# A change to a kernel

A Trainium2 kernel in raw Bass. Each change is traced through the code before it is run; then its result is given, and at the end why.

## The inputs

From the reference program:

~~~python
kernel_name = 'mk_adaln_d2_jaxref_r8_3e0628'
~~~

The reference program's inputs, by name, type and shape:

~~~text
L0_attn_x: float32 [8, 512, 128]
L0_attn_w: float32 [128]
L0_attn_u: float32 [128]
L0_attn_time_mix_k: float32 [1, 1, 128]
L0_attn_time_mix_v: float32 [1, 1, 128]
L0_attn_time_mix_r: float32 [1, 1, 128]
L0_attn_Wk: float32 [128, 128]
L0_attn_Wv: float32 [128, 128]
L0_attn_Wr: float32 [128, 128]
L0_attn_Wo: float32 [128, 128]
L0_ffn_weight: float32 [128, 128]
L0_ffn_bias: float32 [128]
L0_c: float32 [8, 128]
L0_wmod: float32 [128, 768]
L1_attn_w_cq: float32 [128, 96]
L1_attn_g_qnorm: float32 [96]
L1_attn_w_dq_nope: float32 [96, 512]
L1_attn_w_dq_rope: float32 [96, 1024]
L1_attn_w_ckv: float32 [128, 32]
L1_attn_g_kvnorm: float32 [32]
L1_attn_w_dk_nope: float32 [32, 512]
L1_attn_w_dv: float32 [32, 512]
L1_attn_w_krope: float32 [128, 64]
L1_attn_w_imp: float32 [128, 1]
L1_attn_w_selk: float32 [128, 1536]
L1_attn_w_selv: float32 [128, 512]
L1_attn_w_wink: float32 [128, 1536]
L1_attn_w_winv: float32 [128, 512]
L1_attn_w_gate: float32 [128, 3]
L1_attn_w_proj: float32 [512, 128]
L1_ffn_wf: float32 [128, 128]
L1_ffn_uf: float32 [128, 128]
L1_ffn_bf: float32 [128]
L1_ffn_wi: float32 [128, 128]
L1_ffn_ui: float32 [128, 128]
L1_ffn_bi: float32 [128]
L1_ffn_wc: float32 [128, 128]
L1_ffn_uc: float32 [128, 128]
L1_ffn_bc: float32 [128]
L1_ffn_wo: float32 [128, 128]
L1_ffn_uo: float32 [128, 128]
L1_ffn_bo: float32 [128]
L1_ffn_in_c: float32 [128]
L1_c: float32 [8, 128]
L1_wmod: float32 [128, 768]
~~~

## The kernel

This version passes the check below. Parts that the changes do not touch are left out, as marked.

~~~python
from contextlib import ExitStack
import concourse.bass as bass
import numpy as np
from concourse import mybir
ALU = mybir.AluOpType
ACT = mybir.ActivationFunctionType
F32 = mybir.dt.float32
BF16 = mybir.dt.bfloat16
FP16 = mybir.dt.float16
FP8 = mybir.dt.float8e4
AX_X = mybir.AxisListType.X
ds = bass.ds
P = 128
B, T = 8, 512
NT = T // P
# ... lines 16 to 28 left out
WIDE = [("c", 2 * B), ("vecs", 11), ("gap", 31), ("ident", P), ("wkT", P), ("wvT", P), ("wrT", P), ("woT", P), ("ffn", P),
# ... lines 30 to 60 left out
def group_tasks(q, g, last=False, first=False):
# ... lines 62 to 97 left out
        before = [] if tasks is START else START if tasks is FIRST else START + FIRST
# ... lines 99 to 110 left out
        self.first, self.last = tasks is FIRST, tasks is LAST
# ... lines 112 to 120 left out
    def at(self, step, who=None):
# ... lines 122 to 147 left out
        self.eng, self.sem, self.base, self.n, self.total = eng, sem, 0, 0, 0
# ... lines 149 to 161 left out
    def settle(self, n=None):
        self.eng.wait_ge(self.sem, self.base + (self.n if n is None else n))
def build(nc, wide_d, mods_d, lat_d, x_d, out_d):
    with ExitStack() as ctx:
        def sb(name, shape, dt=F32):
            return ctx.enter_context(nc.sbuf_tensor(name, shape, dt))
        def sem(name):
            return ctx.enter_context(nc.semaphore(name))
        bank = [ctx.enter_context(nc.psum_tensor(f"bank{n}", [P, 512], F32)) for n in range(8)]
# ... lines 171 to 177 left out
        X = sb("X", [P, B * T])
# ... lines 179 to 245 left out
        rw = cv(T)
        wog = cv(P)
# ... lines 248 to 250 left out
        x1 = cv(2, NT, P)
# ... lines 252 to 294 left out
        st6, mv, rstd = few(NT, 6), few(NT, 2), few(NT)
        st6a, mva = few(NT, 6), few(NT, 2)
        st6b, mvb = few(NT, 6), few(NT, 2)
# ... lines 298 to 304 left out
        nm2 = few(16)
        l2 = few(16)
        gmx = few(HALF_B)
        gsm = few(HALF_B)
        m8 = few(8)
        nwn = cst[:, 0:1]
        wn = cst[:, 1:2]
        hbf = cst[:, 2:3]
        hbi = cst[:, 3:4]
        mhalf = cst[:, 4:12]
        mone = cst[:, 12:16]
        s_mods = sem("mods_loaded")
        s_wide = sem("weights_loaded")
        s_late = sem("attention_weights_loaded")
        s_x = sem("x_loaded")
        s_dve = sem("dve_steps")
        s_pool = sem("pool_steps")
        s_set = sem("pool_setup_done")
        s_lws = sem("latent_weights_scaled")
        s_scr = sem("scores_copied")
        s_x0 = sem("first_x_loaded")
        s_gt = sem("output_gates_in_psum")
        s_gproj = sem("output_gates_ready")
        s_tc = sem("silu_tanh")
        s_silu = sem("silu_ready")
        s_modc = sem("modc_in_psum")
        s_rows = sem("modrow_in_psum")
        s_rowsa = sem("modrow_read_by_act")
        s_ew = sem("exp_w")
        s_setup = sem("dve_setup_done")
        s_var = sem("variance_ready")
        s_rstd = sem("rstd_ready")
        s_var1 = sem("input_moments_ready")
        s_var2 = sem("ffn_moments_ready")
        s_var3 = sem("output_moments_ready")
        s_dev1 = sem("input_deviation_ready")
        s_dev2 = sem("ffn_deviation_ready")
        s_dev3 = sem("output_deviation_ready")
        s_z = sem("z_ready")
        s_zT = sem("zT_in_psum")
        s_h = sem("h_ready")
        s_k = sem("k_in_psum")
        s_v = sem("v_in_psum")
# ... lines 348 to 353 stand in the diff
        s_tr = sem("tanh_r_ready")
        s_rw = sem("rwkv_ready")
        s_wog = sem("gated_wo_ready")
        s_wdg = sem("gated_wd_ready")
        s_y = sem("attn0_in_psum")
        s_n2 = sem("ffn_normed")
        s_h2m = sem("ffn_norm_modulated")
        s_codes = sem("ffn_codes_ready")
        s_xd = sem("xd_ready")
        s_xdT = sem("xdT_in_psum")
        s_xdTr = sem("xdT_read")
        s_ffn = sem("ffn0_in_psum")
        s_z3 = sem("z3_ready")
        s_z3T = sem("z3T_in_psum")
        s_h3 = sem("h3_ready")
        s_sc = sem("scores_in_psum")
        s_rank = sem("rank_ready")
        s_rankT = sem("rankT_in_psum")
        s_ge = sem("gate_exps")
        s_gs = sem("gate_shifted")
        s_hTc = sem("hTc_ready")
        s_zc = sem("zc_ready")
        s_projg = sem("gated_proj_ready")
        s_rr = sem("rms_ready")
        s_nq = sem("normed_latents_ready")
        s_kr = sem("shared_key_rotated")
        s_rope = sem("rotated_ready")
        s_ksd = sem("selected_keys_ready")
        s_krA = sem("shared_key_moved_even")
        s_krB = sem("shared_key_moved_odd")
        s_ksm = sem("selected_keys_moved")
        s_lq = sem("rotated_queries_moved")
        s_lx = sem("rotated_keys_moved")
        s_ln = sem("q_and_latent_parts_moved")
        s_lk = sem("window_parts_moved")
        s_qk = sem("scores_ready")
        s_seen = sem("scores_seen")
        s_max = sem("row_max_ready")
        s_p = sem("probs_ready")
        s_pT = sem("probsT_in_psum")
        s_pa = sem("probsT_moved_by_act")
        s_pd = sem("probsT_moved_by_dve")
        s_pv = sem("half_pv_done")
# ... lines 397 to 430 left out
        def _(sp):
            c_at = WIDE_AT["ident"][0] + P
# ... lines 433 to 437 left out
            for b in range(B):
                sp.dma_start(X[:, b * T:(b + 1) * T].rearrange("p (j c) -> p j c", c=P), xv[:, b]).then_inc(s_x if b else s_x0, 16)
# ... lines 440 to 514 left out
        def _(pool):
# ... lines 516 to 528 left out
            def deviation(b, n, seen, moments, used, made):
                pool.wait_ge(seen, b + 1)
                step(pool.tensor_tensor(vpe, moments[:, :, 1], epsc[:, 0], ALU.add))
                step(pool.tensor_tensor(nmean, moments[:, :, 0], mone, ALU.mult))
# ... lines 533 to 539 left out
            def gate_wo(b):
                if b > 0:
                    pool.wait_ge(s_y, b)
                pool.tensor_tensor(wog, w("woT"), modrow[:, b % 2, 0], ALU.mult).then_inc(s_wog, 1)
            def gate_ffn(b):
                if b > 0:
                    pool.wait_ge(s_ffn, b)
# ... lines 547 to 555 left out
            def modulate_ffn(b):
# ... lines 557 to 561 left out
                pool.tensor_tensor(h2, h2, modrow[:, b % 2:b % 2 + 1, 1].to_broadcast([P, NT, P]), ALU.add).then_inc(s_h2m, 1)
            def rope(turn, kind, k):
# ... lines 564 to 579 left out
                pool.tensor_tensor(stX2, rt[0], rt[1], ALU.add).then_inc(s_rope, 1)
                pool.wait_ge(s_rope, use + 1)
            def shared_key(turn, moved):
# ... lines 583 to 588 left out
                pool.tensor_tensor(stX1[0:ROPE], rt[2][0:ROPE], rt[3][0:ROPE], ALU.add).then_inc(s_kr, 1)
                pool.wait_ge(s_kr, turn.nb + 1)
            def rms(turn):
                pool.wait_ge(s_ga, turn.read("cqkv"))
                step(pool.tensor_tensor(rr, ss, epsc[:, 1:3], ALU.add))
# ... lines 594 to 610 left out
            def norm_out(b):
                pool.wait_ge(s_var, b + 1)
                step(pool.tensor_tensor(vpe, mv[:, :, 1], epsc[:, 0], ALU.add))
# ... lines 614 to 618 left out
            for b in range(-2, B + 2):
# ... lines 620 to 623 left out
                if 0 <= b < B:
                    deviation(b, 1, s_var2, mvb, s_n2, s_dev2)
# ... lines 626 to 629 left out
                if 0 <= b - 1 < B:
                    deviation(b - 1, 2, s_var3, mv, s_z3, s_dev3)
                if 0 <= b < B:
                    modulate_ffn(b)
                if 0 <= b + 1 < B:
                    pool.wait_ge(s_rowsa, b + 2)
# ... lines 636 to 696 left out
        def _(act):
            A = act.activation
            act.wait_ge(s_mods, 32)
            A(silt, w("c"), ACT.Tanh, scale=0.5).then_inc(s_tc, 1)
            act.wait_ge(s_wide, 16)
            A(nwn, vec("w"), ACT.Exp).then_inc(s_ew, 1)
            def row_read(b):
                act.wait_ge(s_rows, b + 1)
                if b > 1:
                    act.wait_ge(s_wdg, b - 1)
                A(modrow[:, b % 2].rearrange("p a c -> p (a c)"), bank[4][:], ACT.Copy).then_inc(s_rowsa, 1)
            def output_gates(n):
                act.wait_ge(s_gt, n + 1)
                A(garow1[:, n * HALF_B:(n + 1) * HALF_B].rearrange("p b c -> p (b c)"), bank[7][:], ACT.Copy).then_inc(s_gproj, 1)
            def normed(dst, src, n):
                for j in range(NT):
                    last = A(dst[:, j], src(j), ACT.Identity, scale=devs[:, n, j:j + 1], bias=moves[:, n, j:j + 1])
                return last
            def rows(b):
                return lambda j: X[:, b * T + j * P:b * T + (j + 1) * P]
            def normed_mix(b):
                act.wait_ge(s_dev1, b + 1)
                if b > 0:
                    act.wait_ge(s_zT, b)
                normed(z, rows(b), 0).then_inc(s_z, 1)
            def mix_input(b):
                act.wait_ge(s_zT, b + 1)
                if b > 0:
                    act.wait_ge(s_r, b)
                A(hA[:, 1:T + 1], bank[0][:], ACT.Identity, bias=modc[:, 0, b:b + 1], scale=modc[:, 1, b:b + 1]).then_inc(s_h, 1)
            def receptance(b):
                act.wait_ge(s_r, b + 1)
                if b > 0:
                    act.wait_ge(s_rw, b)
                A(tr, bank[3][:], ACT.Tanh, scale=0.5).then_inc(s_tr, 1)
            def exponentials(b):
                act.wait_ge(s_qd, b + 1)
                if b > 0:
                    act.wait_ge(s_den, b)
                A(ex[:, 0], qd, ACT.Relu, scale=-1.0, bias=nu[:])
                A(ex[:, 1], qd, ACT.Relu, scale=-1.0, bias=wn)
                A(ex[:, 2], qd, ACT.Relu, bias=vec("u"))
                A(ex[:, 3], qd, ACT.Relu, bias=nwn).then_inc(s_arg, 1)
# ... lines 740 to 746 stand in the diff
                normed(h2, lambda j: x1[:, b % 2, j], 1).then_inc(s_n2, 1)
            def ffn_input(b):
                act.wait_ge(s_xdT, b + 1)
                if b > 0:
# ... lines 751 to 756 stand in the diff
                normed(z3, rows(b), 2).then_inc(s_z3, 1)
            def attention_input(b):
                act.wait_ge(s_z3T, b + 1)
                A(HT[:, b * T:(b + 1) * T], bank[0][:], ACT.Identity, bias=modc[:, 6, b:b + 1],
                  scale=modc[:, 7, b:b + 1], accum_out=hsum[:, b:b + 1]).then_inc(s_h3, 1)
            def positive(sem_, value):
                if not (isinstance(value, int) and value <= 0):
                    act.wait_ge(sem_, value)
            def read(turn, name, k):
                act.wait_ge(s_g, turn.filled(name, k))
                G, p, g = bank[7], turn.p0 + k, turn.g(k)
                if name == "kr":
                    if not turn.tasks is START:
                        act.wait_ge(s_rope, (turn.p0 + 3) * 2)
                    A(rt[0][0:ROPE], G[0:ROPE], ACT.Copy)
                    last = A(rt[1][0:ROPE], G[ROPE:P], ACT.Copy)
                elif name[0] == "x":
                    positive(s_rope, p * 2 + (name[2] == "k"))
                    if name == "x1q" and g == 0:
                        act.wait_ge(s_kr, turn.nb + 1)
                    last = A(rt[int(name[1]) - 1], G[:], ACT.Copy)
                elif name in ("nq", "nk1"):
                    positive(s_ln, (p * 2 + (name == "nk1")) * (16 * HG))
                    last = A(stN, G[:], ACT.Copy)
                elif name == "nk3":
                    positive(s_lk, p * (16 * HG))
                    last = A(stM, G[:], ACT.Copy)
                elif name in ("vw", "vl"):
                    positive(s_pv, (p - 1) * (2 * GR))
                    last = A(V[int(name == "vw")][g % 2].rearrange("p t c -> p (t c)"), G[:], ACT.Copy)
                elif name == "sel":
                    last = A(sel4, G[:, 0:KEEP], ACT.Identity,
                             bias=modc[:, 6, ds(turn.nb, 1)], scale=modc[:, 7, ds(turn.nb, 1)])
                elif name == "cqkv":
                    if not turn.tasks is START:
                        act.wait_ge(s_c, turn.nb)
                    A(lat.rearrange("p j c -> p (j c)"), G[:], ACT.Copy)
                    for j in range(NT):
                        for a, (lo, hi) in enumerate(((0, QL), (QL, P))):
                            at = slice(j * P + lo, j * P + hi)
                            last = A(latT[:, at], G[:, at], ACT.Square, accum_out=ss[:, a, j:j + 1])
                elif name == "nqT":
                    last = A(latT, G[:], ACT.Copy)
                elif name == "z3T":
                    last = A(HT[:, (B - 1) * T:], G[:], ACT.Identity, bias=modc[:, 6, B - 1:B],
# ... lines 802 to 806 left out
                elif name == "vs":
                    for j in range(HG):
                        q = slice(j * KEEP, (j + 1) * KEEP)
                        last = A(vsbd[q, :, j], G[q, 0:NG * VH].rearrange("p (g v) -> p g v", g=NG), ACT.Copy)
                elif name == "z4T":
                    last = A(HT[:, ds(turn.b * T, T)], G[:], ACT.Identity, bias=modc[:, 9, ds(turn.b, 1)],
                             scale=modc[:, 10, ds(turn.b, 1)])
                else:
# ... lines 815 to 818 left out
                    last = A(gate, G[:], ACT.Tanh, bias=bias, scale=scale)
                last.then_inc(s_ga, 1)
            def attend(turn):
                n_units, u0 = len(turn.units), turn.u0
                for s in range(turn.n1):
# ... lines 824 to 828 left out
                    if turn.first and s in (2, 16):
# ... lines 830 to 832 left out
                        A(mine, mine, ACT.Exp, scale=1.0 / T).then_inc(s_ge, 1)
                    k = s - T_LAG
                    if turn.n0 <= k < n_units and MOVER[turn.units[k][3][0]] == "act":
                        act.wait_ge(s_pT, u0 + (k + 1))
                        positive(s_pv, turn.half_free(k))
                        A(turned(turn, k), turned_bank(turn, k), ACT.Copy).then_inc(s_pa, 1)
                    if s < n_units:
                        q, h, a, tiles = turn.units[s]
                        act.wait_ge(s_max, u0 + (s + 1))
                        at_p = 0
                        for t, n, _ in laid(tiles):
                            c = turn.col(s, t)
                            here = Pb[:, s % 4, at_p:at_p + n]
                            done = A(here, here, ACT.Exp, bias=nmax[:, c:c + 1], scale=-1.0, accum_out=lsum[:, c:c + 1])
                            at_p += n
                        done.then_inc(s_p, 1)
                    r, late, known = turn.rows(s, MOVE)
                    if known and late == 0:
                        act.wait_ge(s_sp, turn.r0 + (r + 1))
                        positive(s_nrm, turn.r0 + r)
                        A(ivT, bank[6][:], ACT.Copy).then_inc(s_iv, 1)
                    if s < n_units and s % GU == 13:
                        act.wait_ge(s_s2m, turn.p0 + (s // GU + 1))
                        A(p2, p2, ACT.Exp).then_inc(s_p2, 1)
            start = Turn(START)
            def slot(b, where):
                name = SLOTS.get((b, where))
                if name and READER.get(name, "act") == "act":
                    read(start, name, 0)
            normed_mix(0)
            act.wait_ge(s_setup, 1)
            for b in range(-2, B + 1):
                if b == -1:
                    exponentials(0)
                    row_read(0)
                if 0 < b + 2 < B:
                    normed_mix(b + 2)
                if 0 <= b - 2 < B:
                    normed_attention(b - 2)
                if 0 <= b + 2 < B:
                    mix_input(b + 2)
                if 0 < b < B:
                    row_read(b)
                if 0 <= b < 2:
                    output_gates(b)
                slot(b - 1, "end")
                slot(b, "top")
                if 0 <= b - 2 < B:
                    attention_input(b - 2)
                if 0 < b + 1 < B:
                    exponentials(b + 1)
# ... lines 884 to 892 stand in the diff
            for i in range(B - 1):
                attend(Turn(FULL, i))
            turn = Turn(LAST, B - 1)
            attend(turn)
            for name in TAIL:
                if READER.get(name, "act") == "act":
                    read(turn, name, 0)
            for n, (gate, bias, scale) in enumerate(((gf, hbf, 0.5), (gi, hbi, 0.5), (gg, vec("bc"), 1.0))):
                act.wait_ge(s_tg, n + 1)
                A(gate, bank[n][:], ACT.Tanh, bias=bias, scale=scale).then_inc(s_tga, 1)
            for b in range(B):
                act.wait_ge(s_op, b + 1)
                if b >= 4:
                    act.wait_ge(s_hg, b - 3)
                A(ho[:, b % 4], bank[out_bank[b]][:], ACT.Tanh, bias=vec("bo")).then_inc(s_ho, 1)
        @block.vector
        def _(v):
            step = Steps(v, s_dve)
            TS, TT, STT, CP = v.tensor_scalar, v.tensor_tensor, v.scalar_tensor_tensor, v.tensor_copy
            def relay():
                step.settle()
                CP(cells[:, 1:2], cells[:, 0:1])
            def moments(src, part, out):
                for j in range(NT):
                    last = v.bn_stats(part[:, j], src(j))
                step(last)
                step.settle()
                for j in range(NT):
                    last = v.bn_aggr(out[:, j], part[:, j])
                return last
            def stats(src):
                for j in range(NT):
                    last = v.bn_stats(st6[:, j], src(j))
                step(last)
                relay()
                for j in range(NT):
                    last = v.bn_aggr(mv[:, j], st6[:, j])
                last.then_inc(s_var, 1)
            def quantise(b, src):
                nb = NT * P // MXB
                blocks = src.rearrange("p (n m) -> p n m", m=MXB)
                step(v.tensor_reduce(mxs_(nb), blocks, AX_X, ALU.max, apply_absolute_value=True))
                step.settle()
# ... lines 936 to 942 left out
                TT(codes, blocks, mxi_(nb, 1).to_broadcast([P, nb, MXB]), ALU.mult, saturate=False).then_inc(s_codes, 1)
            def quantise_weight():
# ... lines 945 to 961 left out
                step(TT(q8[:, 0:P], wT, xd[:, 3], ALU.mult, saturate=False))
                relay()
                step(TT(wdT, q8[:, 0:P], xd[:, 2], ALU.mult))
# ... lines 965 to 970 left out
            def gate_fix(x, ta, tb):
# ... lines 972 to 976 left out
                step(STT(x, ta, -1.0, tb, ALU.add, ALU.mult))
            def tile(b, j):
                return X[:, ds(b * T + j * P, P)]
            def norm_mix(b):
# ... lines 981 to 986 left out
                moments(lambda j: tile(b, j), st6a, mva).then_inc(s_var1, 1)
            v.wait_ge(s_tc, 1)
            step(STT(silt, silt, 1.0, w("c"), ALU.add, ALU.mult))
# ... lines 990 to 995 left out
            for n, (name, share) in enumerate((("wkT", "tmk"), ("wvT", "tmv"), ("wrT", "tmr"))):
# ... lines 997 to 1000 left out
                step(TT(wpast[:, n], wpast[:, n], w(name), ALU.subtract))
# ... lines 1002 to 1009 left out
            for n in (1, 4, 7, 10):
                step(TS(modc[:, n], modc[:, n], 1.0, None, ALU.add))
# ... lines 1012 to 1014 left out
            step(TS(brow, modc[:, 5], vec("b0"), None, ALU.mult))
            step.settle()
            CP(cells[:, 1:2], cells[:, 0:1]).then_inc(s_setup, 1)
            def latent_weights():
                v.wait_ge(s_late, 32)
                step(TS(LW[0:QL, 0:DQ_N], LW[0:QL, 0:DQ_N], LW[0:QL, DQ_N:LAT_N], (QL / QD) ** 0.5, ALU.mult, ALU.mult))
                step(TS(LW[QL:P, 0:KV_N], LW[QL:P, 0:KV_N], LW[QL:P, DQ_N:LAT_N], float(KVL) ** 0.5, ALU.mult, ALU.mult))
                step(TS(w("kr"), w("kr"), 1.0 / HEADS, None, ALU.mult))
                step(TS(w("krsw", 0, HALF), w("krsw", 0, HALF), -1.0 / HEADS, None, ALU.mult))
                step(TS(w("krsw", HALF, HALF), w("krsw", HALF, HALF), 1.0 / HEADS, None, ALU.mult))
                step.settle()
                CP(cells[:, 1:2], cells[:, 0:1]).then_inc(s_lws, 1)
            def maxima(b):
                v.wait_ge(s_k, b + 1)
                step(v.tensor_tensor_scan(pp[:, 1:T + 1], wn.to_broadcast([P, T]), bank[1][:], -1e38, ALU.add, ALU.max))
                step.settle()
                if b > 0:
                    v.wait_ge(s_exp, b)
                TT(qd, bank[1][:], pp[:, 0:T], ALU.subtract).then_inc(s_qd, 1)
            def summed(b):
                v.wait_ge(s_exp, b + 1)
                v.wait_ge(s_v, b + 1)
                step(TT(ev, ex[:, 1], bank[2][:], ALU.mult))
                TT(num, ex[:, 0], bank[2][:], ALU.mult).then_inc(s_vr, 1)
                step(v.tensor_tensor_scan(bb[:, 1:T + 1], ex[:, 3], ex[:, 1], 0.0, ALU.mult, ALU.add))
                step.settle()
                step(v.tensor_tensor_scan(aa[:, 1:T + 1], ex[:, 3], ev, 0.0, ALU.mult, ALU.add))
                step(TT(den, ex[:, 2], bb[:, 0:T], ALU.mult))
                step.settle()
                step(TT(num2, ex[:, 2], aa[:, 0:T], ALU.mult))
                step.settle()
                v.wait_ge(s_vr, b + 1)
                step(TT(num, num, num2, ALU.add))
                TT(den, den, ex[:, 0], ALU.add).then_inc(s_den, 1)
            def inverse(b):
                v.wait_ge(s_den, b + 1)
                step(v.reciprocal(den, den))
            def weighted(b):
                step.settle()
                step(TT(num, num, den, ALU.mult))
                step.settle()
                v.wait_ge(s_tr, b + 1)
                if b > 0:
                    v.wait_ge(s_y, b)
# ... lines 1059 to 1076 stand in the diff
                step(CP(stat1[:, b * NT:(b + 1) * NT, 1], devs[:, 2]))
            def norm_latents(b):
                v.wait_ge(s_rr, b + 1)
                rb = rr.rearrange("p a (j o) -> p a j o", o=1)
                TT(lat[:, :, 0:QL], lat[:, :, 0:QL], rb[:, 0].to_broadcast([P, NT, QL]), ALU.mult)
                TT(lat[:, :, QL:P], lat[:, :, QL:P], rb[:, 1].to_broadcast([P, NT, KVL]), ALU.mult).then_inc(s_nq, 1)
            def scores_copied():
                v.wait_ge(s_sc, HALF_B)
                step(CP(top, bank[5][:]))
                CP(marked, bank[5][:]).then_inc(s_scr, 1)
            def top_found():
                step.settle()
                step(v.max(m8, marked))
            def top_marked():
                step.settle()
                step(v.match_replace(marked, m8, marked, -3e38))
            def top_flagged():
                step.settle()
                step(TT(marked, top, marked, ALU.not_equal))
            def top_counted():
                step.settle()
                step(v.tensor_tensor_scan(top, one[:].to_broadcast([P, T]), marked, 0.0, ALU.mult, ALU.add))
            def top_ranked():
                step.settle()
                TT(top, top, marked, ALU.mult).then_inc(s_rank, 1)
            def tokens(b, j):
                return TS(zc[:, j], X[:, ds(b * T + j * P, P)], stat1[:, ds(b * NT + j, 1), 0],
                          stat1[:, ds(b * NT + j, 1), 1], ALU.subtract, ALU.mult)
            def pick(b, j):
                return TS(onehot[:, j], w("iota"), rankT[:, j, ds(b, 1)], None, ALU.is_equal)
            def read(turn, name, k):
                v.wait_ge(s_g, turn.filled(name, k))
                G = bank[7]
                if name == "o2":
                    v.wait_ge(s_nrm, (turn.p0 + k) * GR + 1)
                    TT(ocT, ocT, G[:], ALU.add).then_inc(s_gd, 1)
                    v.wait_ge(s_gd, turn.read("o2", k))
                elif name == "s2":
                    v.transpose(p2, G[:]).then_inc(s_gd, 1)
                elif name == "score":
                    step(CP(top, G[:]))
                    CP(marked, G[:]).then_inc(s_gd, 1)
                    v.wait_ge(s_gd, turn.read("score"))
                elif name == "gates":
# ... lines 1121 to 1125 left out
                    TT(mine, mine, gmx.rearrange("p (b o) -> p b o", o=1).to_broadcast([P, HALF_B, 3]), ALU.subtract).then_inc(s_gs, 1)
# ... lines 1127 to 1131 left out
                elif name == "op":
                    TT(X[:, ds(turn.b * T, T)], X[:, ds(turn.b * T, T)], G[:], ALU.add).then_inc(s_gd, 1)
                else:
# ... lines 1135 to 1137 left out
                    step(TT(ksp[:, 1], kp[:, 1], cosk, ALU.mult))
                    step(TT(kst, kp[:, 2], sink, ALU.mult))
                    step.settle()
                    step(TT(ksp[:, 1], ksp[:, 1], kst, ALU.subtract))
                    step.settle()
                    step(TT(ksp[:, 2], kp[:, 1], sink, ALU.mult))
                    step(TT(kst, kp[:, 2], cosk, ALU.mult))
                    CP(ksp[:, 0], kp[:, 0]).then_inc(s_gd, 1)
                    step.settle()
                    TT(ksp[:, 2], ksp[:, 2], kst, ALU.add).then_inc(s_ksd, 1)
            def normed_out(b):
                v.wait_ge(s_rstd, b + 1)
                v.wait_ge(s_ksm, (b + 1 if isinstance(b, int) else b + 2) * (16 * 3 * HG))
                for j in range(NT):
                    made = TS(z4[:, j], X[:, ds(b * T + j * P, P)], mv[:, j, 0:1], rstd[:, j:j + 1], ALU.subtract, ALU.mult)
                made.then_inc(s_z4, 1)
            def cell_forget(seen, count):
                v.wait_ge(seen, count)
                step(STT(gf, gf, 1.0, c_st, ALU.add, ALU.mult))
            def cell_input():
                return step(STT(gi, gi, 1.0, gg, ALU.add, ALU.mult))
            def cell_sum(before):
                step.settle(before)
                return step(TT(gf, gf, gi, ALU.add))
# ... lines 1162 to 1164 left out
            def attend(turn):
# ... lines 1166 to 1170 left out
                def selected_shifted(q):
# ... lines 1172 to 1174 left out
                    TT(p2v, p2v, nm2.rearrange("p (n o) -> p n o", o=1).to_broadcast([P, 16, KEEP]), ALU.add).then_inc(s_s2m, 1)
                def selected_sums(q):
                    v.wait_ge(s_p2, p0 + (q + 1))
                    mark["l2"] = step(v.tensor_reduce(l2, p2v, AX_X, ALU.add))
# ... lines 1179 to 1202 left out
                def row_normed(r):
# ... lines 1204 to 1208 left out
                    TT(wcT if a else ocT, bank[5][:], ivT, ALU.mult).then_inc(s_nrm, 1)
                def row_added(r):
                    q, a = divmod(r, GR)
                    if a == 1:
                        v.wait_ge(s_nrm, r0 + (r + 1))
                        TT(ocT, ocT, wcT, ALU.add).then_inc(s_comb, 1)
                        v.wait_ge(s_comb, p0 + (q + 1))
                for s in range(turn.n1):
# ... lines 1217 to 1219 left out
                    if s < n_units:
# ... lines 1221 to 1226 left out
                        for t, n, at in laid(tiles):
                            c = turn.col(s, t)
                            last = v.tensor_tensor_reduce(Pb[:, s % 4, at_p:at_p + n],
                                                          bank[turn.score_bank(s)][:, at:at + n],
                                                          w("mask", T - n), -1.0, 3e38, ALU.add, ALU.min, nmax[:, c:c + 1])
# ... lines 1232 to 1285 left out
                    if g == 0 and not turn.first:
                        if at == 0:
                            step(CP(gtc[:, 1], gates[:, ds(turn.nb, 1)].rearrange("p b n -> p (b n)")))
                        if at == 9:
                            v.wait_ge(s_gd, turn.read("op", q - 1))
                            CP(cells[:, 1:2], cells[:, 0:1])
                            stats(lambda j: X[:, ds(turn.b * T + j * P, P)])
# ... lines 1293 to 1303 left out
            for b in range(-2, B + 1):
                if b == 7:
                    read(start, "rank", 0)
                    for j in range(NT):
                        last = pick(0, j)
                    last.then_inc(s_zc, 1)
                if 0 <= b < B:
                    summed(b)
                if 0 <= b + 1 < B:
                    maxima(b + 1)
                if 0 <= b < B:
                    inverse(b)
                if 0 <= b - 1 < B:
                    quantised_ffn(b - 1)
                if 0 <= b < B:
                    weighted(b)
                if b == 7:
                    read(start, "ks", 0)
                if b == 4:
                    norm_latents(0)
                if b == 6:
                    scores_copied()
                    v.wait_ge(s_scr, 1)
                    for n in range(KEEP // 8):
                        top_found()
                        top_marked()
                    top_flagged()
                    top_counted()
                    top_ranked()
                    for j in range(NT):
                        tokens(0, j)
                if b == 0:
                    latent_weights()
                if b == -1:
                    norm_mix(1)
                if 1 < b + 3 < B:
                    norm_mix(b + 3)
                if 0 <= b < B:
                    norm_ffn(b)
                if 0 <= b - 2 < B:
                    keep_moments(b - 2)
                if b == -2:
                    quantise_weight()
                if 0 <= b - 1 < B:
# ... lines 1348 to 1353 stand in the diff
                mine = gates[:, half * HALF_B:(half + 1) * HALF_B]
                v.wait_ge(s_ge, half + 1)
                step(v.tensor_reduce(gsm, mine, AX_X, ALU.add))
                step.settle()
                step(v.reciprocal(gsm, gsm))
                step.settle()
                step(TT(mine, mine, gsm.rearrange("p (b o) -> p b o", o=1).to_broadcast([P, HALF_B, 3]), ALU.mult))
                if half == 0:
                    step.settle()
                    step(CP(gtc[:, 1], gates[:, 0]))
            attend(Turn(FIRST))
            TS(c_st, vec("in_c").to_broadcast([P, T]), 1.0, None, ALU.mult).then_inc(s_c, 1)
            step.settle()
            step.end_part()
            for i in range(B - 1):
                step.loop(i, STEPS_C)
                step(CP(gtc[:, 0], gates[:, ds(i, 1)].rearrange("p b n -> p (b n)")))
                attend(Turn(FULL, i))
            step.end_loop(B - 1)
            step(CP(gtc[:, 0], gates[:, B - 1]))
            turn = Turn(LAST, B - 1)
            attend(turn)
            read(turn, "op", NG - 2)
            v.wait_ge(s_gd, turn.read("op", NG - 2))
            CP(cells[:, 1:2], cells[:, 0:1])
            stats(lambda j: X[:, ds((B - 1) * T + j * P, P)])
            normed_out(B - 1)
            cell_forget(s_tga, 1)
            v.wait_ge(s_tga, 3)
            cell_new(cell_sum(cell_input()))
            v.wait_ge(s_c, B + 1)
            def out_gated(b):
                v.wait_ge(s_ho, b + 1)
                if b >= 4:
                    v.wait_ge(s_oT, b - 3)
                TS(hg[:, b % 4], ho[:, b % 4], modc[:, 11, b:b + 1], None, ALU.mult).then_inc(s_hg, 1)
            def out_added(b):
                v.wait_ge(s_oT, b + 1)
                TT(ob[:, b].rearrange("p j c -> p (j c)"), X[:, b * T:(b + 1) * T], bank[out_bank[b]][:], ALU.add).then_inc(s_ob, 1)
            for b in range(B + 2):
                if b < B:
                    out_gated(b)
                if b >= 2:
                    out_added(b - 2)
        @block.tensor
        def _(pe):
            MM = pe.matmul
            ident = w("ident")
            pe.wait_ge(s_silu, 1)
            for l in range(2):
                for n in range(6):
                    last = MM(bank[0][:, (6 * l + n) * B:(6 * l + n + 1) * B], wmod[:, l, n * P:(n + 1) * P],
                              silu[:, l * B:(l + 1) * B], start=True, stop=True)
            last.then_inc(s_modc, 1)
            pe.wait_ge(s_setup, 1)
            def spread_rows(dst, columns):
                for n, column in enumerate(columns):
                    last = MM(dst[:, n * P:(n + 1) * P], column.to_broadcast([P, P]), ident, start=True, stop=True)
                return last
# ... lines 1413 to 1418 stand in the diff
                    pe.wait_ge(s_gproj, n)
                spread_rows(bank[7], [modc[:, 8, b:b + 1] for b in range(n * HALF_B, (n + 1) * HALF_B)]).then_inc(s_gt, 1)
            def turn(dst, src):
                for j in range(NT):
                    last = pe.transpose(dst[:, j * P:(j + 1) * P], src[:, j], ident)
                return last
            def turn_input(b):
                pe.wait_ge(s_z, b + 1)
                if b > 0:
                    pe.wait_ge(s_h, b)
                if b > 3:
                    pe.wait_ge(s_xdTr, b - 3)
                turn(bank[0], z).then_inc(s_zT, 1)
            def project_key(b):
                pe.wait_ge(s_h, b + 1)
                if b > 0:
                    pe.wait_ge(s_qd, b)
                MM(bank[1][:], w("wkT"), hA[:, 1:T + 1], start=True, stop=False)
                MM(bank[1][:], wpast[:, 0], hA[:, 0:T], start=False, stop=True).then_inc(s_k, 1)
            def project_value(b):
                if b > 0:
                    pe.wait_ge(s_vr, b)
                MM(bank[2][:], w("wvT"), hA[:, 1:T + 1], start=True, stop=False)
                MM(bank[2][:], wpast[:, 1], hA[:, 0:T], start=False, stop=True).then_inc(s_v, 1)
            def project_receptance(b):
                if b > 0:
                    pe.wait_ge(s_tr, b)
# ... lines 1446 to 1455 stand in the diff
                if b > 0:
                    pe.wait_ge(s_h3, b)
                else:
                    pe.wait_ge(s_h, 4)
# ... lines 1460 to 1467 stand in the diff
                    last = MM(bank[6][:, j * P:(j + 1) * P], xdT[:, j * P:(j + 1) * P], wdg, start=False, stop=(j == NT - 1))
                last.then_inc(s_ffn, 1)
            def turn_attention(b):
                pe.wait_ge(s_z3, b + 1)
                pe.wait_ge(s_h, min(b + 5, B))
                pe.wait_ge(s_xdTr, b + 1)
                turn(bank[0], z3).then_inc(s_z3T, 1)
            def score(dst, b):
                pe.wait_ge(s_h3, b + 1)
                at = b % HALF_B * NOPE
                return MM(dst[at:at + NOPE], w("imp").to_broadcast([P, NOPE]), HT[:, b * T:(b + 1) * T], start=True, stop=True)
            def project(dst, name, g):
                if name == "nk1":
                    return MM(dst[:], LW[QL:P, g * P:(g + 1) * P], latT[QL:P], start=True, stop=True)
                part = {"n": 0, "1": 1, "2": 2}[name[0] if name[0] == "n" else name[1]]
                col = (part * NG + g) * P
                if name.endswith("q"):
                    return MM(dst[:], LW[0:QL, col:col + P], latT[0:QL], start=True, stop=True)
                return MM(dst[:], w("wink", col, P), hTc, start=True, stop=True)
            def fill(turn, name, k):
                n = turn.index[name, k]
                if n > 0:
                    _, before, kb = turn.tasks[n - 1]
                    pe.wait_ge(s_gd if READER.get(before) else s_ga, turn.read(before, kb))
                elif turn.tasks is not START:
                    pe.wait_ge(s_ga, turn.act0)
                    pe.wait_ge(s_gd, turn.dve0)
                G, g, p = bank[7], turn.g(k), turn.p0 + k
                if name == "kr":
                    MM(G[0:ROPE], w("kr"), hTc, start=True, stop=True)
                    last = MM(G[ROPE:P], w("krsw"), hTc, start=True, stop=True)
                elif name == "rank":
                    pe.wait_ge(s_rank, 2 if turn.first else 1)
                    for j in range(NT):
                        last = pe.transpose(G[:, j * P:(j + 1) * P], top[:, j * P:(j + 1) * P], ident)
                elif name == "z3T":
                    pe.wait_ge(s_z3, B)
                    last = turn4(G, z3)
                elif name == "score":
                    for b in range(HALF_B, B):
                        last = score(G, b)
                elif name == "gates":
                    half = turn.first * HALF_B
                    pe.wait_ge(s_h3, half + HALF_B)
                    for n in range(3):
                        last = MM(G[:, n * HALF_B:(n + 1) * HALF_B], w("gate", n, 1).to_broadcast([P, P]), hsum[:, half:half + HALF_B],
                                  start=True, stop=True)
                elif name == "sel":
                    pe.wait_ge(s_zc, turn.nb + 1)
                    for j in range(NT):
                        last = MM(G[:, 0:KEEP], zc[:, j], onehot[:, j], start=(j == 0), stop=(j == NT - 1))
                elif name == "ks":
                    for c in range(3 * NG):
                        last = MM(G[:, c * KEEP:(c + 1) * KEEP], w("selk", c * P, P), sel4, start=True, stop=True)
                elif name == "cqkv":
                    pe.wait_ge(s_hTc, turn.nb + 1)
                    for j in range(NT):
                        last = MM(G[:, j * P:(j + 1) * P], hTc[:, j * P:(j + 1) * P], w("cqkv"), start=True, stop=True)
# ... lines 1526 to 1528 left out
                elif name == "vs":
                    for j in range(HG):
                        mine = w("selv").rearrange("p (g j v) -> p g j v", g=NG, j=HG)[:, :, j]
                        last = MM(G[j * KEEP:(j + 1) * KEEP, 0:NG * VH].rearrange("p (g v) -> p g v", g=NG), sel4, mine,
                                  start=True, stop=True)
                elif name == "vw":
                    for t in range(NT):
                        last = MM(G[:, t * P:(t + 1) * P], hTc[:, t * P:(t + 1) * P], w("winv", g * P, P),
                                  start=True, stop=True)
                elif name == "vl":
                    for t in range(NT):
                        last = MM(G[:, t * P:(t + 1) * P], latT[QL:P, t * P:(t + 1) * P],
                                  LW[QL:P, HEADS * VH + g * P:HEADS * VH + (g + 1) * P], start=True, stop=True)
                elif name == "s2":
                    if g == 0:
                        pe.wait_ge(s_ksm, turn.nb * (16 * 3 * HG) + 16 * 3 * HG)
                    for j in range(HG):
                        last = MM(G[j * KEEP:(j + 1) * KEEP], KS[0:QD, g, j], Qb[g % 2][0:QD, j], start=True, stop=True)
                elif name == "o2":
                    pe.wait_ge(s_p2t, p + 1)
                    last = MM(G[:], vsbd[:, g].rearrange("p j v -> p (j v)"), p2T, start=True, stop=True)
                elif name == "op":
# ... lines 1551 to 1553 left out
                    for t in range(NT):
                        last = MM(G[:, t * P:(t + 1) * P], ocT[:, (NT - 1 - t) * P:(NT - t) * P], projg[:, g],
# ... lines 1556 to 1559 left out
                elif name in ("gf", "gi", "gc"):
                    pe.wait_ge(s_c, turn.b + 1)
                    MM(G[:], w(f"w{name[1]}T"), HT[:, ds(turn.b * T, T)], start=True, stop=False)
                    last = MM(G[:], w(f"u{name[1]}T"), c_st, start=False, stop=True)
# ... lines 1564 to 1567 left out
            def attend(turn):
                n_units, u0, p0 = len(turn.units), turn.u0, turn.p0
                def values(r, low):
# ... lines 1571 to 1583 left out
                    for c in range(top + 1):
                        n = P if c == top else 2 * P
                        for h in range(HG):
                            rows = slice(h * VH, (h + 1) * VH)
                            last = MM(bank[5][rows, low * 2 * P:low * 2 * P + n], V[a][turn.g(q) % 2][:, c, rows],
                                      PT[low][:, h, c * 2 * P:c * 2 * P + n], start=(c == 0), stop=(c == top))
                    last.then_inc(s_pv, 1)
                def spread(r):
# ... lines 1592 to 1595 left out
                    for n in range(NT):
                        last = pe.transpose(bank[6][:, n * P:(n + 1) * P], ivX[:, n * P:(n + 1) * P], ident)
                    last.then_inc(s_sp, 1)
                for s in range(turn.n1):
                    if s < n_units:
# ... lines 1601 to 1617 left out
                        for t, n, at in laid(tiles):
                            last = MM(B_[:, at:at + n], query(t), Kb[a][g % 2][0:QD, h, 0:n], start=True, stop=True)
# ... lines 1620 to 1628 left out
                    if turn.n0 <= k < n_units:
# ... lines 1630 to 1638 left out
                        for n, c in enumerate(order):
                            last = pe.transpose(bank[3 + k % 2][:, n * P:(n + 1) * P], Pb[:, k % 4, c * P:(c + 1) * P], ident)
# ... lines 1641 to 1683 left out
            def gate_past(n, name):
                MM(bank[n][:], w(f"u{name}T"), c_st, start=True, stop=False)
            def gate_now(n, name):
                MM(bank[n][:], w(f"w{name}T"), HT[:, (B - 1) * T:], start=False, stop=True).then_inc(s_tg, 1)
            def out_first(b):
                MM(bank[out_bank[b]][:], w("wo2T"), HT[:, b * T:(b + 1) * T], start=True, stop=False)
            def out_cell(b):
                MM(bank[out_bank[b]][:], w("uoT"), c_st, start=False, stop=True).then_inc(s_op, 1)
            def out_turned(b):
                pe.wait_ge(s_hg, b + 1)
                for j in range(NT):
                    last = pe.transpose(bank[out_bank[b]][:, j * P:(j + 1) * P], hg[:, b % 4, j * P:(j + 1) * P], ident)
# ... lines 1696 to 1772 left out
~~~

## The check

Each version is built for the chip and then run in the instruction-level simulator with its race detector on. The run must end, and the outputs must be finite and agree with the reference within bounds. A version can fail by a data race, a semaphore race, a deadlock, NaN or inf, wrong values, a read of memory that it has not written, or a refusal by the build. The simulator fills memory that was never written with NaN and refuses most reads of bytes that still belong to an earlier tile. The race detector takes semaphore waits and drains, with what follows from them, as order. Queue order serves between TensorE's matmuls and transposes, except in the row-tile case below; on another engine it does not order a compute instruction's write after an earlier compute instruction's read, whatever the distance. It also counts as data races, when nothing orders them, two engines on one PSUM bank and 32-partition quadrant, reads included; two matmuls from different row tiles of one tiling mode into one bank and quadrant; and two Pool instructions in which different Q7 cores both read or both write the same 16 partitions, the cores being counted from each operand's start partition. A wait on an engine's compute instruction covers its earlier compute instructions. Most reads of SBUF or PSUM bytes last written under another tensor's name are refused, padding included.

## Change 1, to the kernel above

~~~diff
--- before.py
+++ after.py
@@ -348,6 +348,8 @@
         s_r = sem("r_in_psum")
         s_qd = sem("key_gap_ready")
         s_den = sem("denominator_summed")
+        s_x1 = sem("x1_kept")
+        s_x2 = sem("x2_kept")
         s_arg = sem("exponents_ready")
         s_exp = sem("exps_ready")
         s_vr = sem("v_read")
@@ -740,7 +742,16 @@
                 act.wait_ge(s_arg, b + 1)
                 A(ex[:, 0:2], ex[:, 0:2], ACT.Exp, scale=-1.0)
                 A(ex[:, 2:4], ex[:, 2:4], ACT.Exp, scale=-1.0).then_inc(s_exp, 1)
+            def keep_ffn(b):
+                act.wait_ge(s_y, b + 1)
+                if b > 1:
+                    act.wait_ge(s_ffn, b - 1)
+                A(x1[:, b % 2].rearrange("p a c -> p (a c)"), bank[4][:], ACT.Copy).then_inc(s_x1, 1)
+            def keep_attention(b):
+                act.wait_ge(s_ffn, b + 1)
+                A(X[:, b * T:(b + 1) * T], bank[6][:], ACT.Copy).then_inc(s_x2, 1)
             def normed_ffn(b):
+                act.wait_ge(s_x1, b + 1)
                 act.wait_ge(s_dev2, b + 1)
                 if b > 0:
                     act.wait_ge(s_codes, b)
@@ -751,6 +762,7 @@
                     act.wait_ge(s_ffn, b)
                 A(xdT, bank[0][:], ACT.Copy).then_inc(s_xdTr, 1)
             def normed_attention(b):
+                act.wait_ge(s_x2, b + 1)
                 act.wait_ge(s_dev3, b + 1)
                 if b > 0:
                     act.wait_ge(s_z3T, b)
@@ -884,9 +896,13 @@
                 if 0 <= b + 1 < B:
                     receptance(b + 1)
                 slot(b, "mid")
+                if 0 <= b < B:
+                    keep_ffn(b)
                 if 0 <= b - 1 < B:
                     ffn_input(b - 1)
                 slot(b, "out")
+                if 0 <= b - 1 < B:
+                    keep_attention(b - 1)
                 if 0 <= b < B:
                     normed_ffn(b)
             attend(Turn(FIRST))
@@ -1059,18 +1075,13 @@
                 STT(rw, tr, 1.0, num, ALU.add, ALU.mult).then_inc(s_rw, 1)
             def norm_ffn(b):
                 v.wait_ge(s_y, b + 1)
-                kept = x1[:, b % 2]
-                step(TT(kept.rearrange("p a c -> p (a c)"), X[:, b * T:(b + 1) * T], bank[4][:], ALU.add))
-                step.settle()
-                moments(lambda j: kept[:, j], st6b, mvb).then_inc(s_var2, 1)
+                moments(lambda j: bank[4][:, j * P:(j + 1) * P], st6b, mvb).then_inc(s_var2, 1)
             def quantised_ffn(b):
                 v.wait_ge(s_h2m, b + 1)
                 quantise(b, h2.rearrange("p a c -> p (a c)"))
             def norm_attention(b):
                 v.wait_ge(s_ffn, b + 1)
-                step(TT(X[:, b * T:(b + 1) * T], x1[:, b % 2].rearrange("p a c -> p (a c)"), bank[6][:], ALU.add))
-                step.settle()
-                moments(lambda j: tile(b, j), st6, mv).then_inc(s_var3, 1)
+                moments(lambda j: bank[6][:, j * P:(j + 1) * P], st6, mv).then_inc(s_var3, 1)
             def keep_moments(b):
                 v.wait_ge(s_z3, b + 1)
                 step(CP(stat1[:, b * NT:(b + 1) * NT, 0], mv[:, :, 0]))
@@ -1348,6 +1359,7 @@
                     norm_attention(b - 1)
             read(start, "gates", 0)
             step.settle()
+            v.wait_ge(s_x2, B)
             v.wait_ge(s_h3, B - 1)
             v.wait_ge(s_pool, STEPS_POOL_A)
             def gates_normed(half):
@@ -1413,6 +1425,7 @@
             def rows(b):
                 if b > 0:
                     pe.wait_ge(s_var2, b)
+                    pe.wait_ge(s_x1, b)
                 spread_rows(bank[4], [modc[:, n, b:b + 1] for n in range(2, 6)]).then_inc(s_rows, 1)
             def output_gates(n):
                 if n > 0:
@@ -1446,10 +1459,12 @@
                 MM(bank[3][:], w("wrT"), hA[:, 1:T + 1], start=True, stop=False)
                 MM(bank[3][:], wpast[:, 2], hA[:, 0:T], start=False, stop=True).then_inc(s_r, 1)
             def project_out(b):
+                pe.wait_ge(s_rowsa, b + 1)
+                MM(bank[4][:], ident, X[:, b * T:(b + 1) * T], start=True, stop=False)
                 pe.wait_ge(s_rw, b + 1)
                 pe.wait_ge(s_wog, b + 1)
                 for j in range(NT):
-                    last = MM(bank[4][:, j * P:(j + 1) * P], rw[:, j * P:(j + 1) * P], wog, start=True, stop=True)
+                    last = MM(bank[4][:, j * P:(j + 1) * P], rw[:, j * P:(j + 1) * P], wog, start=False, stop=(j == NT - 1))
                 last.then_inc(s_y, 1)
             def ffn(b):
                 pe.wait_ge(s_xd, b + 1)
@@ -1460,8 +1475,11 @@
                 turn(bank[0], xd).then_inc(s_xdT, 1)
                 if b > 0:
                     pe.wait_ge(s_var3, b)
+                    pe.wait_ge(s_x2, b)
                 MM(bank[6][:].rearrange("p (j c) -> p j c", c=P), brow[:, b:b + 1].to_broadcast([P, P]),
                    ident.rearrange("p (o c) -> p o c", o=1).to_broadcast([P, NT, P]), start=True, stop=False)
+                pe.wait_ge(s_x1, b + 1)
+                MM(bank[6][:], ident, x1[:, b % 2].rearrange("p a c -> p (a c)"), start=False, stop=False)
                 pe.wait_ge(s_xdTr, b + 1)
                 pe.wait_ge(s_wdg, b + 1)
                 for j in range(NT):
~~~

### Trace

1. The hunks, in the diff's order.
 - Semaphores: `s_x1` and `s_x2` are added.
 - ACT: `keep_ffn(b)` copies `bank[4]` to `x1[:, b % 2]` and increments `s_x1`. `keep_attention(b)` copies `bank[6]` to `X[:, b*T:(b+1)*T]` and increments `s_x2`.
 - ACT: `normed_ffn` gains a wait on `s_x1`, and `normed_attention` gains one on `s_x2`.
 - ACT loop: `keep_ffn(b)` goes before `ffn_input(b - 1)`; `keep_attention(b - 1)` goes before `normed_ffn(b)`.
 - DVE: `norm_ffn` and `norm_attention` lose their adds and the settles after them, and take `bn_stats` from `bank[4]` and `bank[6]`. A wait `s_x2 >= B` comes after the loop.
 - PE: `rows(b)` waits on `s_x1`. `project_out` waits on `s_rowsa`, starts `bank[4]` with `ident` times `X`, and accumulates the four output blocks. `ffn` waits on `s_x2` and `s_x1`, and adds `ident` times `x1` in `bank[6]`.

2. Semaphores. Each new one has a single incrementing line on ACT, +1 per b. With B = 8, both end at 8. The DVE wait `v.wait_ge(s_x2, B)` needs `keep_attention(7)`. ACT reaches it at b = 8, since its loop is `range(-2, B + 1)` and `0 <= b - 1 < B` holds. The count closes.

3. Operands. Does the new accumulation respect the PSUM bits? In `project_out`, the 512-column ident matmul has `start=True`, and the four 128-column matmuls follow with `start=False`. By the Trainium skill's PSUM page, the first matmul clears the bits of the whole bank for its quadrants and sets those of its columns, so the later four add. The 512 fp32 columns fill one 2 KiB bank exactly. `ident.T @ X` is `X`, so the sum is the old `X + bank[4]`. In `bank[6]`, brow comes with start, then x1, then four blocks. The values agree with the removed adds. `bn_stats` has one PSUM input of 128 columns, and ACT reads PSUM and writes SBUF, so engines and memories are legal. The dtype of `x1` depends on the left-out `cv`, but nothing printed makes it illegal.

4. Bank 4 before the new first matmul. The ident matmul writes the bank that `row_read(b)` reads. `pe.wait_ge(s_rowsa, b + 1)` orders it: `row_read(0)` gives 1 at b = -1, and `row_read(b)` gives b + 1 in trip b, ahead of `keep_ffn(b)`. The next overwrite, `rows(b)`, waits for `s_var2 >= b` and `s_x1 >= b`, so both readers of batch b - 1 have finished. Writer against readers is closed.

5. Buffer reuse of `x1`. `keep_ffn(2)` overwrites slot 0, last read by `normed_ffn(0)` on ACT and by the ident matmul of PE `ffn(0)`. ACT waits `s_ffn >= 1`, which is `ffn(0)` complete. `ffn(0)` waits on `s_xd`, and the chain behind it comes from `s_codes`, quantised from the `h2` that `normed_ffn(0)` wrote; `quantised_ffn` waits on `s_h2m`. The left-out maker of `xd` is the only unprinted link. For b = 7, `s_ffn >= 6` covers `ffn(5)`, again the same slot. No fault is shown.

6. `X`. Does `keep_attention(b)` overwrite rows still being read? PE's ident matmul on `X` precedes `s_y`, and `ffn(b)` reads `x1`, which ACT filled after `s_y`. `keep_attention` waits on `s_ffn >= b + 1`, so the matmul is done. `normed_attention` waits on `s_x2 >= b + 1` before reading the new rows. `tokens(0, j)` at b = 6 on DVE follows `keep_moments`, whose `s_z3` wait follows ACT's read after `s_x2`. Closed.

7. Deadlock. In trip b, ACT now waits `s_y >= b + 1` before `ffn_input(b - 1)`, whose `s_xdTr` PE needs in `ffn(b - 1)`. If PE issued `ffn(b - 1)` ahead of `project_out(b)`, the queues would wait on each other. PE's loop stands in left-out lines 1641 to 1683, so the order cannot be settled from the print. DVE places `norm_ffn(b)` ahead of `norm_attention(b - 1)`, which fits `project_out(b)` coming first. At b = 0, `ffn_input(-1)` is not issued, so trip 0 does not hit this.

8. Who reads bank 4 after `s_y`? On DVE, `norm_ffn(b)` runs `v.wait_ge(s_y, b + 1)` and then `moments(lambda j: bank[4][:, j * P:(j + 1) * P], st6b, mvb)`. On ACT, `keep_ffn(b)` runs `act.wait_ge(s_y, b + 1)` and then the whole-bank `ACT.Copy`. For b = 0 both are released by `s_y = 1`, and the `b > 1` wait does not apply. Both cover 128 partitions, hence all four quadrants of `bank[4]`. Does anything order the two?

9. From ACT to DVE: the copy's increment `s_x1` is awaited by PE `rows(b + 1)`, PE `ffn(b)` and ACT `normed_ffn(b)`. `norm_ffn(b)` does not wait on it. The DVE work ahead of it is `summed(b)`, `maxima(b + 1)`, `inverse(b)`, `quantised_ffn(b - 1)`, `weighted(b)` and `norm_mix(b + 3)`. Its printed waits come from ACT work placed before `keep_ffn(b)`: `exponentials(b)`, `receptance(b)` and `normed_ffn(b - 1)`. The waits of `norm_mix` in lines 981 to 986 are left out, but they do not name the new semaphore, which the diff introduces.

10. From DVE to ACT: `s_var2` is awaited by Pool `deviation(b, 1, ...)` and by PE `rows(b + 1)`. Pool's result reaches ACT as `s_dev2` inside `normed_ffn(b)`, after `keep_ffn(b)`. PE's `rows(b + 1)` also waits `s_x1 >= b + 1`, so it cannot precede the copy. The `mid` slot's table is left out, but no printed wait makes the copy follow the statistics. Thus the two reads of the bank are unordered.

11. Two reads look harmless by value, but the Trainium skill's PSUM page states that ScalarE and VectorE reading one bank and quadrant together raise a collision and mostly return wrong data, and the check counts reads too. Before the change only DVE read this output of `project_out`, so the conflict is new.

12. Bank 6 repeats it: `norm_attention(b)` and `keep_attention(b)` each wait only for `s_ffn >= b + 1`, then DVE and ACT read all four quadrants. The `s_x2` waits sit in `normed_attention`, in `ffn(b + 1)` and after the DVE loop, none between the two readers.

13. Ranking: the bank 4 pair is met first, at b = 0, and is unordered by the printed semaphores. The bank 6 pair follows. The PE order in step 7 is only a possibility. Values, counts and operand rules close. The forecast is a data race, as a PSUM bank conflict between `keep_ffn` and `norm_ffn`.

Verdict before the run: it fails with a data race (chance of passing: 5 in 100).

### Result

The version failed with a data race.

~~~text
PsumBankConflict: PSUM bank conflict (core 0): DVE READ(bank4) and the earlier Activation READ(bank4) both use PSUM bank 4, partitions 0-31, and nothing orders them: the earlier instruction is Activation instruction #34 and engine DVE is only synchronized with Activation instructions through #25.
Prior Instruction I-2796 : ACT Activation wait:S[attn0_in_psum]>=1 out=[dt.float32@arena_set+26976:[[32832, 128], [1, 512]]] in=[dt.float32@bank4_set:[[512, 128], [1, 512]], 0, 1, 0] func=ActivationFunctionType.Copy  update:S[x1_kept]++1
Current Instruction I-8015 : DVE BNStats wait:S[attn0_in_psum]>=1 out=[dt.float32@small_set+68:[[320, 128], [1, 6]]] in=[dt.float32@bank4_set:[[512, 128], [1, 128]]] 
~~~

## Trying a fix

Steps 8 to 11 found this fault: Activation instruction #34, I-2796, is the `bank[4]` copy of `keep_ffn(0)`, while DVE's BNStats I-8015 knows Activation only through #25. Step 12's `bank[6]` pair is mended too. `norm_ffn` should wait on `s_x1`, and `keep_attention` on `s_var3`.

~~~diff
--- before.py
+++ after.py
@@ -749,4 +749,5 @@
                 A(x1[:, b % 2].rearrange("p a c -> p (a c)"), bank[4][:], ACT.Copy).then_inc(s_x1, 1)
             def keep_attention(b):
+                act.wait_ge(s_var3, b + 1)
                 act.wait_ge(s_ffn, b + 1)
                 A(X[:, b * T:(b + 1) * T], bank[6][:], ACT.Copy).then_inc(s_x2, 1)
@@ -1075,4 +1076,5 @@
                 STT(rw, tr, 1.0, num, ALU.add, ALU.mult).then_inc(s_rw, 1)
             def norm_ffn(b):
+                v.wait_ge(s_x1, b + 1)
                 v.wait_ge(s_y, b + 1)
                 moments(lambda j: bank[4][:, j * P:(j + 1) * P], st6b, mvb).then_inc(s_var2, 1)
~~~

Bank 4 is now copied before its statistics, and bank 6 is read by DVE before ACT copies it. In each trip the DVE waits only for ACT work placed before `normed_ffn(b)`, and `norm_attention(b - 1)` needs nothing after `keep_attention(b - 1)`, so no printed cycle arises. The START `gates` read stays behind the loop, and nothing in the START loops waits for it. The left-out PE order of step 7 may still hide a deadlock, and a later race may appear. Chance of passing: 77 in 100.

The patched version passed the check.

The pass confirms both waits together; neither was run alone, and the patched version was not run on a chip. The patch cures the fault: on each bank one reader now follows the other, which gives up the overlap that the rule forbids. On `bank[6]` the copy also waits for the `bn_aggr` calls, which do not read the bank, because `s_var3` is raised by the last of them. The copies and the matmul additions stay. The older `s_y` wait in `norm_ffn` and the `s_ffn` wait in `keep_attention` are now implied by the added ones. The deadlock feared from the left-out PE order did not occur.

## Why change 1 failed

The deciding rule is in the check and on the Trainium skill's PSUM page: two engines may not be in one bank and 32-partition quadrant together, reads included. Before the change the same `s_y` wait was safe because DVE was the only reader of that sum.

A chip would be harmed too whenever the reads overlap: the page records an error for ScalarE reads against VectorE reads, even on the same bytes, and mostly wrong data for the readers.

The trace in hindsight. The forecast was right. Steps 8, 10 and 11 and the conclusion of step 9 hold and decided it.

Step 9 is incomplete, without harm to its conclusion: ahead of `norm_ffn(0)` DVE also runs `latent_weights()`, which waits on `s_late`, and the waits on `s_v` and `s_k` in `summed` and `maxima` are fed by PE, so the printed waits do not all come from ACT work; none of them is on `s_x1`.

Step 9 leaned on the left-out lines of `norm_mix`, step 10 on the left-out slot table, step 5 on the unprinted maker of `xd`; the failing run settles 9 and 10 for this pair. Step 5 is wrong to call that maker the only unprinted link: the start of `modulate_ffn`, where its chain would have to wait for `normed_ffn`, stands in left-out lines 557 to 561. The PE order doubted in step 7 stays left out; the patched version leaves the order of ACT and PE work as it was and ran to its end, which removes the deadlock doubt. The bank 6 pair of step 12 was never reported, since the failing version stopped first; the patched version orders it by `s_var3`.

To carry over. When a change adds a second engine that reads a PSUM result, check that the two readers are ordered with each other wherever they touch one bank and quadrant, since a shared wait on the producer orders neither and reads collide too.
